# Graph attention followed by a top-3 mixture-of-experts feed-forward layer

A Trainium2 kernel in raw Bass, and a series of changes to it. Each change is traced through the code, then its result is given.

The first phase runs 16 groups of four 128-token tiles as a software pipeline through `stages`: normalisation, attention, routing, and a scatter of each token row into the DRAM `lists` of its three experts, while the expert weights are split into high and low parts in `split_w`. The second phase, `each_tile`, walks 208 list slots and then 64 shared-expert tiles; `sp` loads rows into four `xs` buffers and expert weights into a four-slot `ring`. Tensor transposes, multiplies by the gate-up weights, transposes the hidden rows and multiplies by the down weights, with Scalar and Vector emptying PSUM pairs chosen by `u % 2`. GpSimd reads each row's destination and gate and scatters the results into `routed`; shared tiles later add three routed rows and are stored to `out`. Only counting semaphores order the engines, such as `s_xl` for row loads, `s_w` for weights, `s_dn` for finished products and `s_fin` for finished tiles.

## The inputs

The reference program's inputs, by name, type and shape:

~~~text
x: float32 [64, 128, 256]
adj: int32 [128, 128]
L0_gnn_W: float32 [256, 128]
L0_gnn_a: float32 [2, 128, 1]
L0_ffn_gate_w: float32 [16, 256]
L0_ffn_expert_bias: float32 [16]
L0_ffn_shared_gate_up: float32 [512, 256]
L0_ffn_shared_down: float32 [256, 256]
L0_ffn_expert_gate_up: float32 [16, 512, 256]
L0_ffn_expert_down: float32 [16, 256, 256]
~~~

## The kernel

This version passes the check below. Parts that the changes do not touch are left out, as marked.

~~~python
from contextlib import ExitStack
import concourse.bass as bass
from concourse import mybir
ALU = mybir.AluOpType
ACT = mybir.ActivationFunctionType
AX_X = mybir.AxisListType.X
F32 = mybir.dt.float32
F32R = mybir.dt.float32r
BF16 = mybir.dt.bfloat16
I32 = mybir.dt.int32
U32 = mybir.dt.uint32
P = 128
TILES = 64
TOKENS = TILES * P
D = 256
KD = D // P
O = 128
FF = 256
KF = FF // P
E = 16
TOP = 3
EPS = 1e-5
SLOPE = 0.2
NEG = -1e9
GS = 4
GROUPS = TILES // GS
REGION = TOKENS + P
TAG, GATE = D, D + E
ROW = D + 2 * E
LIST_ROWS = E * REGION + P
NO_ROW = 4 * TOKENS * TOP
SLOTS = (TOKENS * TOP + E * (P - 1)) // P
SLOTS += -SLOTS % 4
WIDE = 2 * FF
WX = KD * WIDE + KF * D
RING = 4
C_ID, C_LOW = 0, P
C_IOTA = 2 * P
C_BASE = C_IOTA + E
C_TAG = C_BASE + E
C_TILE = C_TAG + GS
C_PAD = C_TILE + 2
C_ONE = C_PAD + ROW
C_MOVE = C_ONE + E
C_ALL = C_MOVE + E
LN1_STEPS, ATT_STEPS, X1_STEPS, ROUTE_STEPS, POS_STEPS = 7, 3, 9, 13, 4
GROUP_SCATTERS = GS * TOP
# ... lines 48 to 62 left out
def build(nc, x, adj, w, wt, at, gate_wt, bias, weights, consts, out):
    with ExitStack() as ctx:
        def sb(name, shape, dt):
            return ctx.enter_context(nc.sbuf_tensor(name, shape, dt))
        def sem(name):
            return ctx.enter_context(nc.semaphore(name))
        def wait(eng, s, value):
            if not (isinstance(value, int) and value <= 0):
                eng.wait_ge(s, value)
        def wait_alone(eng, s, value):
            value = value if isinstance(value, int) else eng.to_reg(value)
            eng.wait_ge(s_const, 16 * CONSTS)
            eng.wait_ge(s, value)
        lists = nc.dram_tensor("lists", [LIST_ROWS, ROW], F32).ap()
        split_w = nc.dram_tensor("split_w", [E, P, 2, WX], F32).ap()
        routed = nc.dram_tensor("routed", [TOKENS * TOP, D], F32).ap()
# ... lines 79 to 150 left out
        hid = sb("hid", [P, 2, FF], F32)
        hTh = sb("hTh", [P, 2, KF, P], F32R)
        hTl = sb("hTl", [P, 2, KF, P], F32R)
        ysb = [sb(f"ysb_{i}", [P, D], F32) for i in range(4)]
        yr = ring[:, 0].rearrange("p h c -> p (h c)").bitcast(F32).rearrange("p (u c) -> p u c", u=4)
        bank = [ctx.enter_context(nc.psum_tensor(f"bank{i}", [P, 512], F32)) for i in range(8)]
        p_t = bank[0:2]
        p_h = bank[2:4]
        p_n, p_pt, p_o = bank[4], bank[4], bank[6]
        p_lg = bank[7][:, 0:GS * E]
        p_rk = bank[5][:, 0:GS * E]
        p_xT, p_gu, p_hT, p_y = bank[0:2], bank[2:4], bank[4:6], bank[6:8]
        s_const = sem("const_loaded")
        s_x = [sem(f"x_loaded{i}") for i in range(2)]
        s_wa = sem("wa_product")
        s_prep = sem("vector_prepared")
        s_win = sem("weights_in")
# ... lines 168 to 219 left out
        CONSTS = 7
        xg = x.rearrange("(g j) p d -> g p j d", j=GS)
        def each_group(eng, body):
            for n in range(-4, 2):
                body(n, n % 2, n // 2)
            with eng.Fori(1, (GROUPS - 4) // 2) as i:
                body(2 * i, 0, i)
                body(2 * i + 1, 1, i)
            for n in range(GROUPS - 4, GROUPS):
                body(n, n % 2, n // 2)
        def ahead(n, p, r, lag):
            if isinstance(n, int) and not 0 <= n + lag < GROUPS:
                return None
            return n + lag, (p + lag) % 2, r + (p + lag) // 2
        def stages(eng, *parts):
            def step(n, p, r):
                for lag, part in parts:
                    g = ahead(n, p, r, lag)
                    if g is not None:
                        part(*g)
            each_group(eng, step)
        def each_tile(eng, body):
            total = SLOTS + TILES
            for j in range(0, 8):
                body(j, j % 4, j // 4, True)
            with eng.Fori(2, SLOTS // 4 - 1) as i:
                for u in range(4):
                    body(4 * i + u, u, i, True)
            for j in range(SLOTS - 4, SLOTS + 4):
                body(j, j % 4, j // 4, j < SLOTS)
            with eng.Fori(SLOTS // 4 + 1, total // 4 - 1) as i:
                for u in range(4):
                    body(4 * i + u, u, i, False)
            for j in range(total - 4, total + 1):
                body(j, j % 4, j // 4, False)
        def kind(j, in_b, lag):
            if not isinstance(j, int):
                return "list" if in_b else "shared"
            return "list" if 0 <= j + lag < SLOTS else "shared" if SLOTS <= j + lag < SLOTS + TILES else None
        block = ctx.enter_context(nc.Block())
        @block.sync
        def _(sp):
            for dst, src in ((cs[:], consts), (wts[:], wt), (ats[:], at), (gws[:], gate_wt), (bias_s[:], bias),
                             (adj_i[:], adj), (wext[:, :, 0:O], w)):
                sp.dma_start(dst, src).then_inc(s_const, 16)
            def load_x(c, p, r):
                wait(sp, s_x[p], 16 * r)
                sp.dma_start(X1[:, bass.ds(4 * c, 4), :], xg[bass.ds(c, 1)].squeeze(0)).then_inc(s_x[p], 16)
            def load_weights(m):
                wait(sp, s_wlo, m)
                sp.dma_start(wst[:], weights[bass.ds(m, 1)].squeeze(0)).then_inc(s_win, 16)
            def store_weights(e, p, r):
                sp.wait_ge(s_whi, e + 2)
                sp.wait_ge(s_wlo, e + 2)
                sp.dma_start(split_w[bass.ds(e, 1)].squeeze(0), ring[:, p].bitcast(F32)).then_inc(s_wout[p], 16)
            for c in range(4):
                load_x(c, c % 2, c // 2)
# ... lines 277 to 280 left out
            def expert_weights(n, p, r):
                load_weights(n + 1)
                store_weights(n, p, r)
            stages(sp, (0, expert_weights))
            sp.wait_ge(s_rows, 1)
            pad = cs[:, C_PAD:C_PAD + ROW]
            sp.dma_start(lists[E * REGION:E * REGION + P, :], pad).then_inc(s_pad[0], 16)
            for e in range(0, E, 2):
                c = sp.value_load(counts_i[0:1, e:e + 1], min_val=0, max_val=TOKENS)
                sp.dma_start(lists[bass.ds(c + e * REGION, P), :], pad).then_inc(s_pad[0], 16)
            sp.wait_ge(s_wout[0], 16 * (E // 2))
            sp.wait_ge(s_wout[1], 16 * (E // 2))
            for e in range(RING - 1):
                wait(sp, s_w, 16 * e)
                sp.dma_start(ring[:, e].bitcast(F32), split_w[e]).then_inc(s_w, 16)
            sp.wait_ge(s_scat[0], 16 * GROUP_SCATTERS * (GROUPS // 2))
            sp.wait_ge(s_scat[1], 16 * GROUP_SCATTERS * (GROUPS // 2))
            sp.wait_ge(s_pad[0], 16 * (E // 2 + 1))
            sp.wait_ge(s_pad[1], 16 * (E // 2))
            def load_tile(j, u):
                e = sp.value_load(table[0:1, 0, bass.ds(j, 1)], min_val=0, max_val=E - 1)
                row = sp.value_load(table[0:1, 1, bass.ds(j, 1)], min_val=0, max_val=E * REGION)
                wait(sp, s_tx, j - 3)
                wait(sp, s_dest, j - 3)
                sp.wait_ge(s_w, 16 * (e + 1))
                sp.dma_start(xs[u][:], lists[bass.ds(row, P), :]).then_inc(s_xl[u], 16)
            def next_expert(j):
                first = sp.value_load(table[0:1, 2, bass.ds(j, 1)], min_val=0, max_val=1)
                with sp.If(first == 1):
                    e = sp.value_load(table[0:1, 0, bass.ds(j, 1)], min_val=0, max_val=E - RING)
                    sp.wait_ge(s_dn, j)
                    sp.wait_ge(s_w, 16 * (e + RING - 1))
                    sp.dma_start(ring[:, bass.ds((e + RING - 1) % RING, 1)].squeeze(1).bitcast(F32),
                                 split_w[bass.ds(e + RING - 1, 1)].squeeze(0)).then_inc(s_w, 16)
                with sp.Else():
                    pass
            for j in range(3):
                load_tile(j, j)
            def step_b(j, u, r, in_b):
                ahead = 3
                if isinstance(j, int) and j == 0:
                    sp.wait_ge(s_w, 16 * (RING - 1))
                    sp.dma_start(ring[:, RING - 1].bitcast(F32), split_w[RING - 1]).then_inc(s_w, 16)
                elif kind(j, in_b, 0) == "list":
                    next_expert(j)
                if kind(j, in_b, ahead) == "list":
                    load_tile(j + ahead, (u + ahead) % 4)
                if kind(j, in_b, 0) == "shared":
                    if isinstance(j, int) and j == SLOTS:
                        for i in range(4):
                            sp.wait_ge(s_ys[i], 16 * (SLOTS // 4))
                    wait(sp, s_fin, 2 * (j - SLOTS - 3) - 1)
                    sp.dma_start(yr[:, u], routed_t[bass.ds(j - SLOTS, 1)].squeeze(0)).then_inc(s_yl[u], 16)
                if kind(j, in_b, -4) == "shared":
                    sp.wait_ge(s_fin, 2 * (j - SLOTS - 3))
                    sp.dma_start(out[bass.ds(j - SLOTS - 4, 1)].squeeze(0),
                                 X1[:, bass.ds(j - SLOTS - 4, 1)].squeeze(1)).then_inc(s_store, 16)
            each_tile(sp, step_b)
            for t in range(TILES - 3, TILES):
                sp.wait_ge(s_fin, 2 * t + 2)
                sp.dma_start(out[t], X1[:, t]).then_inc(s_store, 16)
            sp.wait_ge(s_store, 16 * TILES)
        @block.gpsimd
        def _(pool):
            def scatter(a, p, r):
                wait_alone(pool, s_pos, POS_STEPS * a + POS_STEPS)
                for j in range(GS):
                    for k in range(TOP):
                        i = TOP * j + k
                        nc.gpsimd.indirect_dma_start(
                            out=lists, out_offset=bass.IndirectOffsetOnAxis(ap=pos[p][:, i:i + 1], axis=0),
                            in_=x2[p][:, j, :], in_offset=None).then_inc(s_scat[p], 16)
            stages(pool, (0, scatter))
            def take_dest(j, u, r):
                wait_alone(pool, s_xl[u], 16 * r + 16)
                wait(pool, s_ys[u], 16 * r)
                e = pool.value_load(table[0:1, 0, bass.ds(j, 1)], min_val=0, max_val=E - 1)
                nc.gpsimd.tensor_copy(dest[u][:], xs[u][:, bass.ds(e + TAG, 1)])
                nc.gpsimd.tensor_copy(gate_j[u][:], xs[u][:, bass.ds(e + GATE, 1)]).then_inc(s_dest, 1)
            def scatter_y(j, u):
                wait_alone(pool, s_y, j + 1)
                pool.wait_ge(s_dest, j + 1)
                nc.gpsimd.indirect_dma_start(
                    out=routed, out_offset=bass.IndirectOffsetOnAxis(ap=dest[u][:, 0:1], axis=0),
                    in_=ysb[u][:], in_offset=None, bounds_check=TOKENS * TOP - 1,
                    oob_is_err=False).then_inc(s_ys[u], 16)
            def add_routed(t, u, r0):
                pool.wait_ge(s_yl[u], 16 * r0 + 16)
                for k in range(1, TOP):
                    if k > 1:
                        pool.wait_ge(s_acc, (TOP - 1) * t + k - 1)
                    nc.gpsimd.tensor_tensor(yr[:, u, 0:D], yr[:, u, 0:D], yr[:, u, k * D:(k + 1) * D],
                                            ALU.add).then_inc(s_acc, 1)
            pool.wait_ge(s_rows, 1)
            for j in range(2):
                take_dest(j, j, 0)
            def step_b(j, u, r, in_b):
                if kind(j, in_b, 2) == "list":
                    take_dest(j + 2, (u + 2) % 4, r + (u + 2) // 4)
                if kind(j, in_b, -1) == "list":
                    scatter_y(j - 1, (u - 1) % 4)
                if kind(j, in_b, 0) == "shared":
                    add_routed(j - SLOTS, u, r - SLOTS // 4)
            each_tile(pool, step_b)
        @block.scalar
        def _(act):
            nc.scalar.preload_act_table_set("natural_log_exp_and_others")
            act.wait_ge(s_const, 16 * CONSTS)
            def split_high(m, p, r):
                act.wait_ge(s_win, 16 * m + 16)
                if isinstance(m, int) and m == 0:
                    nc.scalar.activation(shared[:, 0], wst[:], ACT.Copy).then_inc(s_whi, 1)
                    return
                wait(act, s_wout[p], 16 * r)
                nc.scalar.activation(ring[:, p, 0], wst[:], ACT.Copy).then_inc(s_whi, 1)
            def guess(steps, ln_steps, count, nw, g):
                act.wait_ge(ln_steps, count)
                nc.scalar.activation(nw[:, 1], nw[:, 0], ACT.Ln).then_inc(steps, 1)
                act.wait_ge(steps, 2 * g + 1)
                nc.scalar.activation(nw[:, 2], nw[:, 1], ACT.Exp, scale=-0.5).then_inc(steps, 1)
            def guess1(g, p, r):
                guess(s_ex1, s_ln1, LN1_STEPS * g + 3, nw1, g)
            def guess2(b, p, r):
                guess(s_ex2, s_x1, X1_STEPS * b + 5, nw2, b)
            def exp_logits(a, p, r):
                act.wait_ge(s_lg, a + 1)
                wait(act, s_rt, ROUTE_STEPS * (a - 1) + 1)
                nc.scalar.activation(ez[:].rearrange("p j e -> p (j e)"), p_lg, ACT.Exp, scale=-1.0).then_inc(s_ez, 1)
            def slope(b, p, r):
                act.wait_ge(s_nb, b + 1)
                nc.scalar.activation(att[:].rearrange("p j n -> p (j n)"), p_n[:], ACT.Copy, scale=SLOPE).then_inc(s_slope, 1)
            def exp_scores(b, p, r):
                act.wait_ge(s_att, ATT_STEPS * b + ATT_STEPS)
                wait(act, s_tp, b)
                for j in range(GS):
                    last = nc.scalar.activation(prob[:, j], att[:, j], ACT.Exp, bias=nmax[:, j:j + 1],
                                                accum_out=psums[:, j:j + 1])
                last.then_inc(s_exp, 1)
            def norm1(c, p, r):
                act.wait_ge(s_ln1, LN1_STEPS * c + LN1_STEPS)
                wait(act, s_t1, c - 1)
                for j in range(GS):
                    last = nc.scalar.activation(xn1[:, p, j], X1[:, bass.ds(4 * c + j, 1)].squeeze(1), ACT.Identity,
                                                bias=ln1[:, p, j, 1:2], scale=ln1[:, p, j, 0:1])
                last.then_inc(s_xn1, 1)
            def copy_probT(b, p, r):
                act.wait_ge(s_tp, b + 1)
                wait(act, s_out, b)
                nc.scalar.activation(probT[:].rearrange("p j e -> p (j e)"), p_pt[:], ACT.Copy).then_inc(s_pT, 1)
            def copy_xnT(c, p, r):
                act.wait_ge(s_t1, c + 1)
                wait(act, s_h, c)
                nc.scalar.activation(xnT[:, 0], p_t[0][:], ACT.Copy)
                nc.scalar.activation(xnT[:, 1], p_t[1][:], ACT.Copy).then_inc(s_xnT, 1)
            def copy_h(c, p, r):
                act.wait_ge(s_h, c + 1)
                wait(act, s_out, c - 1)
                wait(act, s_x1, X1_STEPS * (c - 2) + 2)
                for i in range(2):
                    last = nc.scalar.activation(hsb[:, p, 2 * i:2 * i + 2],
                                                p_h[i][:, 0:2 * (O + 2)].rearrange("p (j n) -> p j n", j=2), ACT.Copy)
                last.then_inc(s_hsb, 1)
            def norm2(b, p, r):
                act.wait_ge(s_x1, X1_STEPS * b + X1_STEPS)
                wait(act, s_scat[p], 16 * GROUP_SCATTERS * r)
                for j in range(GS):
                    t = 4 * b + j
                    last = nc.scalar.activation(x2[p][:, j, 0:D], X1[:, bass.ds(t, 1)].squeeze(1), ACT.Identity,
                                                bias=ln2[:, bass.ds(t, 1), 1], scale=ln2[:, bass.ds(t, 1), 0])
                last.then_inc(s_x2, 1)
            def copy_x2T(b, p, r):
                act.wait_ge(s_t2, b + 1)
                wait(act, s_lg, b)
                nc.scalar.activation(x2T[:, 0], p_t[0][:], ACT.Copy)
                nc.scalar.activation(x2T[:, 1], p_t[1][:], ACT.Copy).then_inc(s_x2T, 1)
            def split_next(n, p, r):
                split_high(n + 1, p, r)
            split_high(0, 0, 0)
            stages(act, (2, slope), (3, norm1), (1, guess2), (3, copy_xnT), (2, exp_scores), (3, copy_h), (2, copy_probT),
                   (1, norm2), (1, copy_x2T), (4, guess1), (0, split_next), (1, exp_logits))
            act.wait_ge(s_rows, 1)
            for e in range(1, E, 2):
                c = act.value_load(counts_i[0:1, e:e + 1], min_val=0, max_val=TOKENS)
                act.dma_start(lists[bass.ds(c + e * REGION, P), :], cs[:, C_PAD:C_PAD + ROW]).then_inc(s_pad[1], 16)
            def tile_high(j, u):
                act.wait_ge(s_tx, j + 1)
                nc.scalar.activation(xTh[:, u % 2].rearrange("p k t -> p (k t)"), p_xT[u % 2][:, 0:D],
                                     ACT.Copy).then_inc(s_xh, 1)
            def hidden_high(j, u):
                act.wait_ge(s_th, j + 1)
                nc.scalar.activation(hTh[:, u % 2].rearrange("p k t -> p (k t)"), p_hT[u % 2][:, 0:FF],
                                     ACT.Copy).then_inc(s_hh, 1)
            def silu(j, u):
                act.wait_ge(s_gu, j + 1)
                nc.scalar.activation(gate[:, u % 2], p_gu[u % 2][:, 0:FF], ACT.Silu).then_inc(s_sg, 1)
            def result(j, u, r):
                act.wait_ge(s_dn, j + 1)
                wait(act, s_ys[u], 16 * r)
                act.wait_ge(s_dest, j + 1)
                nc.scalar.activation(ysb[u][:], p_y[u % 2][:, 0:D], ACT.Copy, scale=gate_j[u][:, 0:1]).then_inc(s_y, 1)
            def norm_shared(j, u):
                t = j - SLOTS
                wait(act, s_tx, j - 3)
                if isinstance(j, int) and j < SLOTS + 4:
                    act.wait_ge(s_dest, j - 3)
                nc.scalar.activation(xs[u][:, 0:D], X1[:, bass.ds(t, 1)].squeeze(1), ACT.Identity,
                                     bias=ln2[:, bass.ds(t, 1), 1], scale=ln2[:, bass.ds(t, 1), 0]).then_inc(s_xsh, 1)
            tile_high(0, 0)
            tile_high(1, 1)
            def step_b(j, u, r, in_b):
                if kind(j, in_b, -1):
                    hidden_high(j - 1, (u - 1) % 4)
                if kind(j, in_b, 3) == "shared":
                    norm_shared(j + 3, (u + 3) % 4)
                if kind(j, in_b, 0):
                    silu(j, u)
                if kind(j, in_b, 2):
                    tile_high(j + 2, (u + 2) % 4)
                if kind(j, in_b, -1) == "list":
                    result(j - 1, (u - 1) % 4, r + (u - 1) // 4)
            each_tile(act, step_b)
        @block.vector
        def _(dve):
            dve.wait_ge(s_const, 16 * CONSTS)
            nc.vector.tensor_copy(low_ones[:, 0:P], cs[:, C_LOW:C_LOW + P])
            nc.vector.memset(low_ones[:, P:2 * P], 1.0)
# ... lines 507 to 512 left out
            nc.vector.tensor_copy(wext[:, :, O:O + 2],
                                  p_h[0][:, 0:2 * KD].rearrange("p (k c) -> p k c", k=KD)).then_inc(s_prep, 1)
            def split_low(m, p):
                dve.wait_ge(s_whi, m + 1)
                first = isinstance(m, int) and m == 0
                dst = shared if first else ring[:, p]
                nc.vector.tensor_tensor(dst[:, 1], wst[:], dst[:, 0].bitcast(F32), ALU.subtract).then_inc(s_wlo, 1)
            def attention(b, p, r):
                dve.wait_ge(s_slope, b + 1)
                at0 = ATT_STEPS * b
                pn = p_n[:].rearrange("p (j n) -> p j n", j=GS)
                nc.vector.tensor_tensor(att[:], att[:], pn, ALU.max).then_inc(s_att, 1)
                dve.wait_ge(s_att, at0 + 1)
                nc.vector.tensor_tensor(att[:], att[:], mask[:].unsqueeze(1).to_broadcast([P, GS, P]),
                                        ALU.add).then_inc(s_att, 1)
                dve.wait_ge(s_att, at0 + 2)
                nc.vector.tensor_reduce(nmax[:], att[:], AX_X, ALU.max, negate=True).then_inc(s_att, 1)
            def stats1(c, p, r):
                wait_alone(dve, s_x[p], 16 * r + 16)
                at0 = LN1_STEPS * c
                for j in range(GS):
                    last = nc.vector.bn_stats(st[:, j], X1[:, bass.ds(4 * c + j, 1)].squeeze(1))
                last.then_inc(s_ln1, 1)
                wait_alone(dve, s_ln1, at0 + 1)
                for j in range(GS):
                    last = nc.vector.bn_aggr(mv[:, j], st[:, j])
                last.then_inc(s_ln1, 1)
                dve.wait_ge(s_ln1, at0 + 2)
                nc.vector.tensor_scalar(nw1[:, 0], mv[:, :, 1], EPS, None, ALU.add).then_inc(s_ln1, 1)
            def newton(steps, at0, nw, mean, scale, shift):
                nc.vector.scalar_tensor_tensor(nw[:, 3], nw[:, 0], -0.5, nw[:, 2], ALU.mult, ALU.mult).then_inc(steps, 1)
                dve.wait_ge(steps, at0 + 1)
                nc.vector.tensor_tensor(nw[:, 4], nw[:, 3], nw[:, 2], ALU.mult).then_inc(steps, 1)
                dve.wait_ge(steps, at0 + 2)
                nc.vector.scalar_tensor_tensor(scale, nw[:, 4], 1.5, nw[:, 2], ALU.add, ALU.mult).then_inc(steps, 1)
                dve.wait_ge(steps, at0 + 3)
                nc.vector.scalar_tensor_tensor(shift, mean, -1.0, scale, ALU.mult, ALU.mult).then_inc(steps, 1)
            def newton1(c, p, r):
                dve.wait_ge(s_ex1, 2 * c + 2)
                wait(dve, s_xn1, c - 1)
                newton(s_ln1, LN1_STEPS * c + 3, nw1, mv[:, :, 0], ln1[:, p, :, 0], ln1[:, p, :, 1])
            def add_graph(b, p, r):
# ... lines 555 to 562 left out
                xh = X1[:, bass.ds(4 * b, GS), O:D]
                nc.vector.tensor_tensor(xh, xh, hsb[:, p, :, 0:O], ALU.add).then_inc(s_x1, 1)
                wait_alone(dve, s_x1, at0 + 2)
                for j in range(GS):
# ... lines 567 to 574 left out
            def newton2(b, p, r):
                dve.wait_ge(s_ex2, 2 * b + 2)
                newton(s_x1, X1_STEPS * b + 5, nw2, mv2[:, :, 0], ln2[:, bass.ds(4 * b, GS), 0],
                       ln2[:, bass.ds(4 * b, GS), 1])
# ... lines 579 to 642 left out
            def split_next(n, p, r):
                split_low(n + 1, p)
# ... lines 645 to 647 left out
            dve.wait_ge(s_cnt, 1)
            nc.vector.tensor_copy(cnt[:], bank[7][:, 0:E]).then_inc(s_tb, 1)
            dve.wait_ge(s_tb, 1)
            nc.vector.tensor_scalar(ntf[:], cnt[:], 1.0 / P, (P - 1) / 2 / P, ALU.mult, ALU.add).then_inc(s_tb, 1)
# ... lines 652 to 680 left out
            nc.vector.tensor_tensor(tv[:, 2], ej[:, 3], ej[:, 6], ALU.mult).then_inc(s_tb, 1)
            dve.wait_ge(s_tb, 10)
            nc.vector.tensor_scalar(tv[:, 1], ej[:, 5], float(E * REGION), None, ALU.min).then_inc(s_tb, 1)
            dve.wait_ge(s_tb, 12)
            nc.vector.tensor_copy(table[:, 0:2].rearrange("p v j -> p (v j)"), bank[6][0:1, :])
            nc.vector.tensor_copy(table[:, 2:4].rearrange("p v j -> p (v j)"), bank[5][0:1, :]).then_inc(s_rows, 1)
            def tile_low(j, u):
                dve.wait_ge(s_xh, j + 1)
                nc.vector.tensor_tensor(xTl[:, u % 2].rearrange("p k t -> p (k t)"), p_xT[u % 2][:, 0:D],
                                        xTh[:, u % 2].rearrange("p k t -> p (k t)").bitcast(F32),
                                        ALU.subtract).then_inc(s_xlo, 1)
            def hidden_low(j, u):
                dve.wait_ge(s_hh, j + 1)
                nc.vector.tensor_tensor(hTl[:, u % 2].rearrange("p k t -> p (k t)"), p_hT[u % 2][:, 0:FF],
                                        hTh[:, u % 2].rearrange("p k t -> p (k t)").bitcast(F32),
                                        ALU.subtract).then_inc(s_hl, 1)
            def multiply(j, u):
                dve.wait_ge(s_sg, j + 1)
                nc.vector.tensor_tensor(hid[:, u % 2], p_gu[u % 2][:, FF:WIDE], gate[:, u % 2],
                                        ALU.mult).then_inc(s_hid, 1)
            def finish(j, u):
                t = j - SLOTS
                xt = X1[:, bass.ds(t, 1)].squeeze(1)
                dve.wait_ge(s_acc, (TOP - 1) * (t + 1))
                dve.wait_ge(s_xsh, t + 1)
                nc.vector.tensor_tensor(xt, yr[:, u, 0:D], xt, ALU.add).then_inc(s_fin, 1)
                dve.wait_ge(s_fin, 2 * t + 1)
                dve.wait_ge(s_dn, j + 1)
                nc.vector.tensor_tensor(xt, p_y[u % 2][:, 0:D], xt, ALU.add).then_inc(s_fin, 1)
            tile_low(0, 0)
            tile_low(1, 1)
            def step_b(j, u, r, in_b):
                if kind(j, in_b, -1):
                    hidden_low(j - 1, (u - 1) % 4)
                if kind(j, in_b, 0):
                    multiply(j, u)
                if kind(j, in_b, 2):
                    tile_low(j + 2, (u + 2) % 4)
                if kind(j, in_b, -1) == "shared":
                    finish(j - 1, (u - 1) % 4)
            each_tile(dve, step_b)
        @block.tensor
        def _(pe):
            pe.wait_ge(s_const, 16 * CONSTS)
            for k in range(KD):
                last = nc.tensor.matmul(p_h[0][:, 2 * k:2 * k + 2], wts[:, k * P:(k + 1) * P], ats[:],
                                        start=True, stop=True)
            last.then_inc(s_wa, 1)
            pe.wait_ge(s_prep, 3)
            def score_sums(b, p, r):
                pe.wait_ge(s_hsb, b + 1)
                wait(pe, s_pT, b)
                for j in range(GS):
                    dst = p_n[:, j * P:(j + 1) * P]
                    nc.tensor.matmul(dst, hsb[:, p, j, O + 1:O + 2].to_broadcast([P, P]), ident, start=True, stop=False)
                    last = nc.tensor.matmul(dst, ident, hsb[:, p, j, O:O + 1].to_broadcast([P, P]),
                                            start=False, stop=True)
                last.then_inc(s_nb, 1)
            def transpose_prob(b, p, r):
                pe.wait_ge(s_exp, b + 1)
                for j in range(GS):
                    last = nc.tensor.transpose(p_pt[:, j * P:(j + 1) * P], prob[:, j], ident)
                last.then_inc(s_tp, 1)
            def transpose_xn1(c, p, r):
                pe.wait_ge(s_xn1, c + 1)
                wait(pe, s_x2T, c - 2)
                wait(pe, s_xnT, c)
                for k in range(KD):
                    for j in range(GS):
                        last = nc.tensor.transpose(p_t[k][:, j * P:(j + 1) * P], xn1[:, p, j, k * P:(k + 1) * P], ident)
                last.then_inc(s_t1, 1)
            def attend(b, p, r):
                pe.wait_ge(s_pT, b + 1)
                wait(pe, s_x1, X1_STEPS * (b - 1) + 2)
                for j in range(GS):
                    last = nc.tensor.matmul(p_o[:, j * O:(j + 1) * O], probT[:, j], hsb[:, p, j, 0:O],
                                            start=True, stop=True)
                last.then_inc(s_out, 1)
            def ranks(a, p, r):
                pe.wait_ge(s_rt, ROUTE_STEPS * a + 8)
                nc.tensor.matmul(p_rk, lower, taken[:].rearrange("p j e -> p (j e)"), start=True, stop=False)
                for j in range(GS - 1):
                    n = GS - 1 - j
                    nc.tensor.matmul(p_rk[:, (j + 1) * E:].rearrange("p (j e) -> p j e", j=n), ones,
                                     taken[:, j:j + 1].to_broadcast([P, n, E]), start=False, stop=False)
                nc.tensor.matmul(p_rk.rearrange("p (j e) -> p j e", j=GS), ones,
                                 before[:, p:p + 1].to_broadcast([P, GS, E]), start=False, stop=True).then_inc(s_rk, 1)
            def project(c, p, r):
                pe.wait_ge(s_xnT, c + 1)
                wait(pe, s_hsb, c)
                for j in range(GS):
                    for k in range(KD):
                        last = nc.tensor.matmul(p_h[j // 2][:, (j % 2) * (O + 2):(j % 2 + 1) * (O + 2)],
                                                xnT[:, k, j * P:(j + 1) * P], wext[:, k],
                                                start=(k == 0), stop=(k == KD - 1))
                last.then_inc(s_h, 1)
            def transpose_x2(b, p, r):
                pe.wait_ge(s_x2, b + 1)
                for k in range(KD):
                    for j in range(GS):
                        last = nc.tensor.transpose(p_t[k][:, j * P:(j + 1) * P], x2[p][:, j, k * P:(k + 1) * P], ident)
                last.then_inc(s_t2, 1)
            def logits(b, p, r):
                pe.wait_ge(s_x2T, b + 1)
                wait(pe, s_ez, b)
                for j in range(GS):
                    for k in range(KD):
                        last = nc.tensor.matmul(p_lg[:, j * E:(j + 1) * E], x2T[:, k, j * P:(j + 1) * P], gws[:, k],
                                                start=(k == 0), stop=(k == KD - 1))
                last.then_inc(s_lg, 1)
# ... lines 791 to 793 left out
            pe.wait_ge(s_pos, POS_STEPS * GROUPS)
            nc.tensor.matmul(bank[7][:, 0:E], ones, before[:, GROUPS % 2], start=True, stop=True).then_inc(s_cnt, 1)
            pe.wait_ge(s_tb, 11)
            for v in range(4):
                for h in range(2):
                    at0 = (v % 2) * 2 * P + h * P
                    last = nc.tensor.matmul(bank[6 - v // 2][0:1, at0:at0 + P], tv[:, v, h:h + 1], ident,
                                            start=True, stop=True)
            last.then_inc(s_tb, 1)
            pe.wait_ge(s_rows, 1)
            def transpose_tile(j, u, r, what):
                if what == "list":
                    pe.wait_ge(s_xl[u], 16 * r + 16)
                else:
                    pe.wait_ge(s_xsh, j - SLOTS + 1)
                for k in range(KD):
                    last = nc.tensor.transpose(p_xT[u % 2][:, k * P:(k + 1) * P], xs[u][:, k * P:(k + 1) * P], ident)
                last.then_inc(s_tx, 1)
            ring_w = ring[:].rearrange("p r h c -> p (r h c)")
            places = [pe.alloc_register(f"place{i}") for i in range(4)]
            def load_place(j, u):
                pe.reg_load(places[u], table[0:1, 3, bass.ds(j, 1)])
            def product(dst, xh, xl, u, what, at0, width, first, last_one):
                if what == "shared":
                    wh, wl = (shared[:, h, at0:at0 + width] for h in range(2))
                else:
                    place = pe.snap(places[u], min_val=0, max_val=(RING - 1) * 2 * WX)
                    wh, wl = (ring_w[:, bass.ds(place + (h * WX + at0), width)] for h in range(2))
                nc.tensor.matmul(dst, xh, wh, start=first, stop=False)
                nc.tensor.matmul(dst, xl, wh, start=False, stop=False)
                return nc.tensor.matmul(dst, xh, wl, start=False, stop=last_one)
            def gate_up(j, u, what, k):
                if k == 0:
                    pe.wait_ge(s_xlo, j + 1)
                last = product(p_gu[u % 2][:, 0:WIDE], xTh[:, u % 2, k], xTl[:, u % 2, k], u, what, k * WIDE, WIDE,
                               k == 0, k == KD - 1)
                if k == KD - 1:
                    last.then_inc(s_gu, 1)
            def transpose_hidden(j, u):
                pe.wait_ge(s_hid, j + 1)
                for k in range(KF):
                    last = nc.tensor.transpose(p_hT[u % 2][:, k * P:(k + 1) * P], hid[:, u % 2, k * P:(k + 1) * P], ident)
                last.then_inc(s_th, 1)
            def down(j, u, what):
                pe.wait_ge(s_hl, j + 1)
                for k in range(KF):
                    last = product(p_y[u % 2][:, 0:D], hTh[:, u % 2, k], hTl[:, u % 2, k], u, what,
                                   KD * WIDE + k * D, D, k == 0, k == KF - 1)
                last.then_inc(s_dn, 1)
            load_place(0, 0)
            transpose_tile(0, 0, 0, "list")
            transpose_tile(1, 1, 0, "list")
            def step_b(j, u, r, in_b):
                what = kind(j, in_b, 0)
                if what:
                    gate_up(j, u, what, 0)
                if kind(j, in_b, -1):
                    transpose_hidden(j - 1, (u - 1) % 4)
                if what:
                    gate_up(j, u, what, 1)
                if kind(j, in_b, 2):
                    transpose_tile(j + 2, (u + 2) % 4, r + (u + 2) // 4, kind(j, in_b, 2))
                if kind(j, in_b, 1) == "list":
                    load_place(j + 1, (u + 1) % 4)
                if kind(j, in_b, -1):
                    down(j - 1, (u - 1) % 4, kind(j, in_b, -1))
            each_tile(pe, step_b)
def kernel(x, adj, L0_gnn_W, L0_gnn_a, L0_ffn_gate_w, L0_ffn_expert_bias, L0_ffn_shared_gate_up,
           L0_ffn_shared_down, L0_ffn_expert_gate_up, L0_ffn_expert_down):
    import numpy as np
    import concourse.bacc as bacc
    from concourse.bass_utils import run_bass_kernel_spmd
    def chunks(a):
        n, kp, m = a.shape
        return a.reshape(n, kp // P, P, m).transpose(0, 2, 1, 3).reshape(n, P, -1)
    gate_up = np.concatenate([np.asarray(L0_ffn_shared_gate_up)[None], np.asarray(L0_ffn_expert_gate_up)])
    down = np.concatenate([np.asarray(L0_ffn_shared_down)[None], np.asarray(L0_ffn_expert_down)])
    weights = np.concatenate([chunks(gate_up.transpose(0, 2, 1)), chunks(down.transpose(0, 2, 1))], axis=2)
    w = np.asarray(L0_gnn_W)
    arrays = {
        "x": np.asarray(x),
        "adj": np.asarray(adj),
        "w": chunks(w[None])[0].reshape(P, KD, O),
        "wt": w.T,
        "at": np.asarray(L0_gnn_a)[:, :, 0].T,
        "gate_wt": chunks(np.asarray(L0_ffn_gate_w).T[None])[0].reshape(P, KD, E),
        "bias": np.broadcast_to(np.asarray(L0_ffn_expert_bias), (P, E)),
        "weights": weights,
        "consts": constants(),
    }
    arrays = {f"in_{k}": np.ascontiguousarray(v) for k, v in arrays.items()}
    nc = bacc.Bacc("TRN2", target_bir_lowering=False, num_devices=1)
    aps = [nc.dram_tensor(k, v.shape, mybir.dt.from_np(v.dtype), kind="ExternalInput").ap() for k, v in arrays.items()]
    out = nc.dram_tensor("out_0", (TILES, P, D), F32, kind="ExternalOutput").ap()
    build(nc, *aps, out)
    r = run_bass_kernel_spmd(nc, [arrays], core_ids=[0])
    return r.results[0]["out_0"]
~~~

## The check

Each version is built for the chip and then run in the instruction-level simulator with its race detector on. The run must end, and the outputs must be finite and agree with the reference within bounds. A version can fail by a data race (a PSUM bank conflict among them), a semaphore race, a deadlock, NaN or inf, wrong values, a read of memory that it has not written, or a refusal by the build. The simulator fills memory that was never written with NaN and refuses most reads of bytes that still belong to an earlier tile.

## Change 1, to the kernel above

~~~diff
--- before.py
+++ after.py
@@ -297,12 +297,12 @@
             sp.wait_ge(s_scat[1], 16 * GROUP_SCATTERS * (GROUPS // 2))
             sp.wait_ge(s_pad[0], 16 * (E // 2 + 1))
             sp.wait_ge(s_pad[1], 16 * (E // 2))
+            first_row = sp.alloc_register("first_row")
             def load_tile(j, u):
-                e = sp.value_load(table[0:1, 0, bass.ds(j, 1)], min_val=0, max_val=E - 1)
-                row = sp.value_load(table[0:1, 1, bass.ds(j, 1)], min_val=0, max_val=E * REGION)
+                sp.reg_load(first_row, table[0:1, 1, bass.ds(j, 1)])
+                row = sp.snap(first_row, min_val=0, max_val=E * REGION)
                 wait(sp, s_tx, j - 3)
                 wait(sp, s_dest, j - 3)
-                sp.wait_ge(s_w, 16 * (e + 1))
                 sp.dma_start(xs[u][:], lists[bass.ds(row, P), :]).then_inc(s_xl[u], 16)
             def next_expert(j):
                 first = sp.value_load(table[0:1, 2, bass.ds(j, 1)], min_val=0, max_val=1)
@@ -372,13 +372,12 @@
                     nc.gpsimd.tensor_tensor(yr[:, u, 0:D], yr[:, u, 0:D], yr[:, u, k * D:(k + 1) * D],
                                             ALU.add).then_inc(s_acc, 1)
             pool.wait_ge(s_rows, 1)
-            for j in range(2):
-                take_dest(j, j, 0)
+            take_dest(0, 0, 0)
             def step_b(j, u, r, in_b):
-                if kind(j, in_b, 2) == "list":
-                    take_dest(j + 2, (u + 2) % 4, r + (u + 2) // 4)
                 if kind(j, in_b, -1) == "list":
                     scatter_y(j - 1, (u - 1) % 4)
+                if kind(j, in_b, 1) == "list":
+                    take_dest(j + 1, (u + 1) % 4, r + (u + 1) // 4)
                 if kind(j, in_b, 0) == "shared":
                     add_routed(j - SLOTS, u, r - SLOTS // 4)
             each_tile(pool, step_b)
@@ -684,6 +683,9 @@
             dve.wait_ge(s_tb, 12)
             nc.vector.tensor_copy(table[:, 0:2].rearrange("p v j -> p (v j)"), bank[6][0:1, :])
             nc.vector.tensor_copy(table[:, 2:4].rearrange("p v j -> p (v j)"), bank[5][0:1, :]).then_inc(s_rows, 1)
+            def weights_in(j):
+                e = dve.value_load(table[0:1, 0, bass.ds(j, 1)], min_val=0, max_val=E - 1)
+                dve.wait_ge(s_w, 16 * (e + 1))
             def tile_low(j, u):
                 dve.wait_ge(s_xh, j + 1)
                 nc.vector.tensor_tensor(xTl[:, u % 2].rearrange("p k t -> p (k t)"), p_xT[u % 2][:, 0:D],
@@ -707,13 +709,17 @@
                 dve.wait_ge(s_fin, 2 * t + 1)
                 dve.wait_ge(s_dn, j + 1)
                 nc.vector.tensor_tensor(xt, p_y[u % 2][:, 0:D], xt, ALU.add).then_inc(s_fin, 1)
+            weights_in(0)
             tile_low(0, 0)
+            weights_in(1)
             tile_low(1, 1)
             def step_b(j, u, r, in_b):
                 if kind(j, in_b, -1):
                     hidden_low(j - 1, (u - 1) % 4)
                 if kind(j, in_b, 0):
                     multiply(j, u)
+                if kind(j, in_b, 2) == "list":
+                    weights_in(j + 2)
                 if kind(j, in_b, 2):
                     tile_low(j + 2, (u + 2) % 4)
                 if kind(j, in_b, -1) == "shared":
~~~

The change moves the `s_w` wait from `load_tile` to a new Vector function `weights_in`, reads the list row through register `first_row`, and runs `take_dest` one tile ahead, after `scatter_y`. Two things are to be checked: whether the `table` copies have completed before `weights_in(0)` loads from `table`, and whether `s_xlo` orders every `gate_up` read of `ring` after the `s_w` count its expert needs.

The two Vector `tensor_copy` calls fill `table`, and the second raises `s_rows`. Tensor, GpSimd and `sp` each wait for `s_rows` at 1 before they load from it. On Vector the next thing that executes is `weights_in(0)`, whose `dve.value_load(table[0:1, 0, bass.ds(j, 1)], ...)` fills a sequencer register to form a wait count. The Trainium skill's PSUM page says that the sequencer waits only until earlier engine instructions are dispatched, not until they complete. Its VectorE page also asks for a semaphore between a Vector write and a Vector read of it. No wait stands between copies and load, so row 0 of `table` is read before the first copy has written it.

For `s_w`, `weights_in(j)` precedes `tile_low(j)` in Vector order, and `gate_up` waits for `s_xlo` at j + 1. `sp` issues each weight load only after the earlier counts are complete, so 16 * (e + 1) means expert e has landed. That place would hold, but the load for tile 0 comes first and reads unwritten bytes.

Verdict: it reads memory that it has not written, or goes out of bounds.

Result: the version read memory that it had not written, or went out of bounds.

~~~text
RuntimeError: Attempt to read data for sbuf tensor table (id: 11) accessed memory that's uninitialized
~~~

## Change 2, to the kernel above

This one passes the check and is taken as given; a later change starts from it.

~~~diff
--- before.py
+++ after.py
@@ -240,9 +240,9 @@
             each_group(eng, step)
         def each_tile(eng, body):
             total = SLOTS + TILES
-            for j in range(0, 8):
+            for j in range(0, 4):
                 body(j, j % 4, j // 4, True)
-            with eng.Fori(2, SLOTS // 4 - 1) as i:
+            with eng.Fori(1, SLOTS // 4 - 1) as i:
                 for u in range(4):
                     body(4 * i + u, u, i, True)
             for j in range(SLOTS - 4, SLOTS + 4):
@@ -298,11 +298,7 @@
             sp.wait_ge(s_pad[0], 16 * (E // 2 + 1))
             sp.wait_ge(s_pad[1], 16 * (E // 2))
             def load_tile(j, u):
-                e = sp.value_load(table[0:1, 0, bass.ds(j, 1)], min_val=0, max_val=E - 1)
                 row = sp.value_load(table[0:1, 1, bass.ds(j, 1)], min_val=0, max_val=E * REGION)
-                wait(sp, s_tx, j - 3)
-                wait(sp, s_dest, j - 3)
-                sp.wait_ge(s_w, 16 * (e + 1))
                 sp.dma_start(xs[u][:], lists[bass.ds(row, P), :]).then_inc(s_xl[u], 16)
             def next_expert(j):
                 first = sp.value_load(table[0:1, 2, bass.ds(j, 1)], min_val=0, max_val=1)
@@ -318,13 +314,15 @@
                 load_tile(j, j)
             def step_b(j, u, r, in_b):
                 ahead = 3
+                if kind(j, in_b, ahead) == "list":
+                    wait(sp, s_tx, j)
+                    wait(sp, s_dest, j)
+                    load_tile(j + ahead, (u + ahead) % 4)
                 if isinstance(j, int) and j == 0:
                     sp.wait_ge(s_w, 16 * (RING - 1))
                     sp.dma_start(ring[:, RING - 1].bitcast(F32), split_w[RING - 1]).then_inc(s_w, 16)
                 elif kind(j, in_b, 0) == "list":
                     next_expert(j)
-                if kind(j, in_b, ahead) == "list":
-                    load_tile(j + ahead, (u + ahead) % 4)
                 if kind(j, in_b, 0) == "shared":
                     if isinstance(j, int) and j == SLOTS:
                         for i in range(4):
@@ -372,13 +370,12 @@
                     nc.gpsimd.tensor_tensor(yr[:, u, 0:D], yr[:, u, 0:D], yr[:, u, k * D:(k + 1) * D],
                                             ALU.add).then_inc(s_acc, 1)
             pool.wait_ge(s_rows, 1)
-            for j in range(2):
-                take_dest(j, j, 0)
+            take_dest(0, 0, 0)
             def step_b(j, u, r, in_b):
-                if kind(j, in_b, 2) == "list":
-                    take_dest(j + 2, (u + 2) % 4, r + (u + 2) // 4)
                 if kind(j, in_b, -1) == "list":
                     scatter_y(j - 1, (u - 1) % 4)
+                if kind(j, in_b, 1) == "list":
+                    take_dest(j + 1, (u + 1) % 4, r + (u + 1) // 4)
                 if kind(j, in_b, 0) == "shared":
                     add_routed(j - SLOTS, u, r - SLOTS // 4)
             each_tile(pool, step_b)
~~~

## Change 3, to the kernel above

~~~diff
--- before.py
+++ after.py
@@ -806,57 +806,54 @@
                     pe.wait_ge(s_xl[u], 16 * r + 16)
                 else:
                     pe.wait_ge(s_xsh, j - SLOTS + 1)
+                wait(pe, s_xlo, j - 1)
                 for k in range(KD):
                     last = nc.tensor.transpose(p_xT[u % 2][:, k * P:(k + 1) * P], xs[u][:, k * P:(k + 1) * P], ident)
                 last.then_inc(s_tx, 1)
-            ring_w = ring[:].rearrange("p r h c -> p (r h c)")
-            places = [pe.alloc_register(f"place{i}") for i in range(4)]
-            def load_place(j, u):
-                pe.reg_load(places[u], table[0:1, 3, bass.ds(j, 1)])
-            def product(dst, xh, xl, u, what, at0, width, first, last_one):
+            def expert(j, what):
                 if what == "shared":
-                    wh, wl = (shared[:, h, at0:at0 + width] for h in range(2))
-                else:
-                    place = pe.snap(places[u], min_val=0, max_val=(RING - 1) * 2 * WX)
-                    wh, wl = (ring_w[:, bass.ds(place + (h * WX + at0), width)] for h in range(2))
-                nc.tensor.matmul(dst, xh, wh, start=first, stop=False)
-                nc.tensor.matmul(dst, xl, wh, start=False, stop=False)
-                return nc.tensor.matmul(dst, xh, wl, start=False, stop=last_one)
-            def gate_up(j, u, what, k):
-                if k == 0:
-                    pe.wait_ge(s_xlo, j + 1)
-                last = product(p_gu[u % 2][:, 0:WIDE], xTh[:, u % 2, k], xTl[:, u % 2, k], u, what, k * WIDE, WIDE,
-                               k == 0, k == KD - 1)
-                if k == KD - 1:
-                    last.then_inc(s_gu, 1)
+                    return shared[:, 0], shared[:, 1]
+                e = pe.value_load(table[0:1, 0, bass.ds(j, 1)], min_val=0, max_val=E - 1)
+                pe.wait_ge(s_w, 16 * (e + 1))
+                slot = bass.ds(e % RING, 1)
+                return ring[:, slot, 0].squeeze(1), ring[:, slot, 1].squeeze(1)
+            def products(dst, xh, xl, wh, wl, width, at0, n):
+                for k in range(n):
+                    cols = slice(at0 + k * width, at0 + (k + 1) * width)
+                    nc.tensor.matmul(dst, xh[:, k], wh[:, cols], start=(k == 0), stop=False)
+                    nc.tensor.matmul(dst, xh[:, k], wl[:, cols], start=False, stop=False)
+                    last = nc.tensor.matmul(dst, xl[:, k], wh[:, cols], start=False, stop=(k == n - 1))
+                return last
+            def gate_up(j, u, what):
+                wh, wl = expert(j, what)
+                pe.wait_ge(s_xlo, j + 1)
+                wait(pe, s_hid, j - 1)
+                products(p_gu[u % 2][:, 0:WIDE], xTh[:, u % 2], xTl[:, u % 2], wh, wl, WIDE, 0, KD).then_inc(s_gu, 1)
             def transpose_hidden(j, u):
                 pe.wait_ge(s_hid, j + 1)
+                wait(pe, s_hl, j - 1)
                 for k in range(KF):
                     last = nc.tensor.transpose(p_hT[u % 2][:, k * P:(k + 1) * P], hid[:, u % 2, k * P:(k + 1) * P], ident)
                 last.then_inc(s_th, 1)
-            def down(j, u, what):
+            def down(j, u, what, before_that):
+                wh, wl = expert(j, what)
                 pe.wait_ge(s_hl, j + 1)
-                for k in range(KF):
-                    last = product(p_y[u % 2][:, 0:D], hTh[:, u % 2, k], hTl[:, u % 2, k], u, what,
-                                   KD * WIDE + k * D, D, k == 0, k == KF - 1)
-                last.then_inc(s_dn, 1)
-            load_place(0, 0)
+                if before_that == "list":
+                    wait(pe, s_y, j - 1)
+                elif before_that == "shared":
+                    wait(pe, s_fin, 2 * (j - 1 - SLOTS))
+                products(p_y[u % 2][:, 0:D], hTh[:, u % 2], hTl[:, u % 2], wh, wl, D, KD * WIDE, KF).then_inc(s_dn, 1)
             transpose_tile(0, 0, 0, "list")
             transpose_tile(1, 1, 0, "list")
             def step_b(j, u, r, in_b):
-                what = kind(j, in_b, 0)
-                if what:
-                    gate_up(j, u, what, 0)
                 if kind(j, in_b, -1):
                     transpose_hidden(j - 1, (u - 1) % 4)
-                if what:
-                    gate_up(j, u, what, 1)
+                if kind(j, in_b, 0):
+                    gate_up(j, u, kind(j, in_b, 0))
                 if kind(j, in_b, 2):
                     transpose_tile(j + 2, (u + 2) % 4, r + (u + 2) // 4, kind(j, in_b, 2))
-                if kind(j, in_b, 1) == "list":
-                    load_place(j + 1, (u + 1) % 4)
                 if kind(j, in_b, -1):
-                    down(j - 1, (u - 1) % 4, kind(j, in_b, -1))
+                    down(j - 1, (u - 1) % 4, kind(j, in_b, -1), kind(j, in_b, -3))
             each_tile(pe, step_b)
 def kernel(x, adj, L0_gnn_W, L0_gnn_a, L0_ffn_gate_w, L0_ffn_expert_bias, L0_ffn_shared_gate_up,
            L0_ffn_shared_down, L0_ffn_expert_gate_up, L0_ffn_expert_down):
~~~

The change rewrites the Tensor engine's expert products to pick the `ring` slot from `table` by `e % RING`, waits there on `s_w`, joins `gate_up` into one call, and adds waits before PSUM reuse. Two things are to be checked: whether `expert` yields the right slot within the engine's registers, and whether each added wait is met by work independent of later Tensor instructions.

`sp` puts expert e into `ring` slot `e % RING`: slots 0 to 3 first, then `(e + RING - 1) % RING`. `expert` picks that slot after `pe.wait_ge(s_rows, 1)`. The columns are 0 to 1023 for two gate-up blocks of 512 and 1024 to 1535 for two down blocks of 256, exactly `WX`. Each loaded index is last used by the `products` call after it. Tensor makes two such loads per list step, where `sp` already makes four in the kernel above, and the four `places` registers go. Slot and registers fit.

At step j, `transpose_hidden(j - 1)` wants `s_hl` at j - 2, which `down(j - 3)` already awaited. `gate_up(j)` wants `s_hid` at j - 1, below the j just awaited. `transpose_tile(j + 2)` wants `s_xlo` at j + 1, just awaited by `gate_up(j)`. `load_tile` awaited the same `s_w` count before it raised `s_xl`. `down(j - 1)` wants `result(j - 3)` or `finish(j - 3)`; these need `down(j - 3)`, issued at step j - 2. No added wait needs a later Tensor instruction.

Verdict: it passes the check.

Result: the version passed the check.

## Change 4, on top of change 2

This one passes the check and is taken as given; later changes start from it.

~~~diff
--- before.py
+++ after.py
@@ -240,9 +240,9 @@
             each_group(eng, step)
         def each_tile(eng, body):
             total = SLOTS + TILES
-            for j in range(0, 4):
+            for j in range(0, 8):
                 body(j, j % 4, j // 4, True)
-            with eng.Fori(1, SLOTS // 4 - 1) as i:
+            with eng.Fori(2, SLOTS // 4 - 1) as i:
                 for u in range(4):
                     body(4 * i + u, u, i, True)
             for j in range(SLOTS - 4, SLOTS + 4):
@@ -297,8 +297,12 @@
             sp.wait_ge(s_scat[1], 16 * GROUP_SCATTERS * (GROUPS // 2))
             sp.wait_ge(s_pad[0], 16 * (E // 2 + 1))
             sp.wait_ge(s_pad[1], 16 * (E // 2))
+            first_row = sp.alloc_register("first_row")
             def load_tile(j, u):
-                row = sp.value_load(table[0:1, 1, bass.ds(j, 1)], min_val=0, max_val=E * REGION)
+                sp.reg_load(first_row, table[0:1, 1, bass.ds(j, 1)])
+                row = sp.snap(first_row, min_val=0, max_val=E * REGION)
+                wait(sp, s_tx, j - 3)
+                wait(sp, s_dest, j - 3)
                 sp.dma_start(xs[u][:], lists[bass.ds(row, P), :]).then_inc(s_xl[u], 16)
             def next_expert(j):
                 first = sp.value_load(table[0:1, 2, bass.ds(j, 1)], min_val=0, max_val=1)
@@ -314,15 +318,13 @@
                 load_tile(j, j)
             def step_b(j, u, r, in_b):
                 ahead = 3
-                if kind(j, in_b, ahead) == "list":
-                    wait(sp, s_tx, j)
-                    wait(sp, s_dest, j)
-                    load_tile(j + ahead, (u + ahead) % 4)
                 if isinstance(j, int) and j == 0:
                     sp.wait_ge(s_w, 16 * (RING - 1))
                     sp.dma_start(ring[:, RING - 1].bitcast(F32), split_w[RING - 1]).then_inc(s_w, 16)
                 elif kind(j, in_b, 0) == "list":
                     next_expert(j)
+                if kind(j, in_b, ahead) == "list":
+                    load_tile(j + ahead, (u + ahead) % 4)
                 if kind(j, in_b, 0) == "shared":
                     if isinstance(j, int) and j == SLOTS:
                         for i in range(4):
@@ -681,6 +683,9 @@
             dve.wait_ge(s_tb, 12)
             nc.vector.tensor_copy(table[:, 0:2].rearrange("p v j -> p (v j)"), bank[6][0:1, :])
             nc.vector.tensor_copy(table[:, 2:4].rearrange("p v j -> p (v j)"), bank[5][0:1, :]).then_inc(s_rows, 1)
+            def weights_in(j):
+                e = dve.value_load(table[0:1, 0, bass.ds(j, 1)], min_val=0, max_val=E - 1)
+                dve.wait_ge(s_w, 16 * (e + 1))
             def tile_low(j, u):
                 dve.wait_ge(s_xh, j + 1)
                 nc.vector.tensor_tensor(xTl[:, u % 2].rearrange("p k t -> p (k t)"), p_xT[u % 2][:, 0:D],
@@ -693,6 +698,7 @@
                                         ALU.subtract).then_inc(s_hl, 1)
             def multiply(j, u):
                 dve.wait_ge(s_sg, j + 1)
+                wait(dve, s_th, j - 1)
                 nc.vector.tensor_tensor(hid[:, u % 2], p_gu[u % 2][:, FF:WIDE], gate[:, u % 2],
                                         ALU.mult).then_inc(s_hid, 1)
             def finish(j, u):
@@ -726,7 +732,7 @@
             pe.wait_ge(s_prep, 3)
             def score_sums(b, p, r):
                 pe.wait_ge(s_hsb, b + 1)
-                wait(pe, s_pT, b)
+                wait(pe, s_att, ATT_STEPS * (b - 1) + 2)
                 for j in range(GS):
                     dst = p_n[:, j * P:(j + 1) * P]
                     nc.tensor.matmul(dst, hsb[:, p, j, O + 1:O + 2].to_broadcast([P, P]), ident, start=True, stop=False)
~~~

## Change 5, on top of change 4

~~~diff
--- before.py
+++ after.py
@@ -238,6 +238,7 @@
                     if g is not None:
                         part(*g)
             each_group(eng, step)
+        DRAIN = 3
         def each_tile(eng, body):
             total = SLOTS + TILES
             for j in range(0, 8):
@@ -250,7 +251,7 @@
             with eng.Fori(SLOTS // 4 + 1, total // 4 - 1) as i:
                 for u in range(4):
                     body(4 * i + u, u, i, False)
-            for j in range(total - 4, total + 1):
+            for j in range(total - 4, total + DRAIN):
                 body(j, j % 4, j // 4, False)
         def kind(j, in_b, lag):
             if not isinstance(j, int):
@@ -321,10 +322,10 @@
                 if isinstance(j, int) and j == 0:
                     sp.wait_ge(s_w, 16 * (RING - 1))
                     sp.dma_start(ring[:, RING - 1].bitcast(F32), split_w[RING - 1]).then_inc(s_w, 16)
-                elif kind(j, in_b, 0) == "list":
-                    next_expert(j)
                 if kind(j, in_b, ahead) == "list":
                     load_tile(j + ahead, (u + ahead) % 4)
+                if kind(j, in_b, 0) == "list" and not (isinstance(j, int) and j < 3):
+                    next_expert(j - 2)
                 if kind(j, in_b, 0) == "shared":
                     if isinstance(j, int) and j == SLOTS:
                         for i in range(4):
@@ -372,14 +373,13 @@
                     nc.gpsimd.tensor_tensor(yr[:, u, 0:D], yr[:, u, 0:D], yr[:, u, k * D:(k + 1) * D],
                                             ALU.add).then_inc(s_acc, 1)
             pool.wait_ge(s_rows, 1)
-            take_dest(0, 0, 0)
             def step_b(j, u, r, in_b):
-                if kind(j, in_b, -1) == "list":
-                    scatter_y(j - 1, (u - 1) % 4)
-                if kind(j, in_b, 1) == "list":
-                    take_dest(j + 1, (u + 1) % 4, r + (u + 1) // 4)
-                if kind(j, in_b, 0) == "shared":
-                    add_routed(j - SLOTS, u, r - SLOTS // 4)
+                if kind(j, in_b, -3) == "list":
+                    scatter_y(j - 3, (u - 3) % 4)
+                if kind(j, in_b, 0) == "list":
+                    take_dest(j, u, r)
+                if kind(j, in_b, -3) == "shared":
+                    add_routed(j - 3 - SLOTS, (u - 3) % 4, r + (u - 3) // 4 - SLOTS // 4)
             each_tile(pool, step_b)
         @block.scalar
         def _(act):
@@ -487,6 +487,8 @@
             tile_high(0, 0)
             tile_high(1, 1)
             def step_b(j, u, r, in_b):
+                if kind(j, in_b, -3) == "list":
+                    result(j - 3, (u - 3) % 4, r + (u - 3) // 4)
                 if kind(j, in_b, -1):
                     hidden_high(j - 1, (u - 1) % 4)
                 if kind(j, in_b, 3) == "shared":
@@ -495,8 +497,6 @@
                     silu(j, u)
                 if kind(j, in_b, 2):
                     tile_high(j + 2, (u + 2) % 4)
-                if kind(j, in_b, -1) == "list":
-                    result(j - 1, (u - 1) % 4, r + (u - 1) // 4)
             each_tile(act, step_b)
         @block.vector
         def _(dve):
@@ -698,7 +698,6 @@
                                         ALU.subtract).then_inc(s_hl, 1)
             def multiply(j, u):
                 dve.wait_ge(s_sg, j + 1)
-                wait(dve, s_th, j - 1)
                 nc.vector.tensor_tensor(hid[:, u % 2], p_gu[u % 2][:, FF:WIDE], gate[:, u % 2],
                                         ALU.mult).then_inc(s_hid, 1)
             def finish(j, u):
@@ -710,17 +709,22 @@
                 dve.wait_ge(s_fin, 2 * t + 1)
                 dve.wait_ge(s_dn, j + 1)
                 nc.vector.tensor_tensor(xt, p_y[u % 2][:, 0:D], xt, ALU.add).then_inc(s_fin, 1)
+            dve.wait_ge(s_rows, 1)
+            weights_in(0)
             tile_low(0, 0)
+            weights_in(1)
             tile_low(1, 1)
             def step_b(j, u, r, in_b):
+                if kind(j, in_b, -3) == "shared":
+                    finish(j - 3, (u - 3) % 4)
                 if kind(j, in_b, -1):
                     hidden_low(j - 1, (u - 1) % 4)
                 if kind(j, in_b, 0):
                     multiply(j, u)
+                if kind(j, in_b, 2) == "list":
+                    weights_in(j + 2)
                 if kind(j, in_b, 2):
                     tile_low(j + 2, (u + 2) % 4)
-                if kind(j, in_b, -1) == "shared":
-                    finish(j - 1, (u - 1) % 4)
             each_tile(dve, step_b)
         @block.tensor
         def _(pe):
@@ -732,7 +736,7 @@
             pe.wait_ge(s_prep, 3)
             def score_sums(b, p, r):
                 pe.wait_ge(s_hsb, b + 1)
-                wait(pe, s_att, ATT_STEPS * (b - 1) + 2)
+                wait(pe, s_pT, b)
                 for j in range(GS):
                     dst = p_n[:, j * P:(j + 1) * P]
                     nc.tensor.matmul(dst, hsb[:, p, j, O + 1:O + 2].to_broadcast([P, P]), ident, start=True, stop=False)
@@ -854,12 +858,12 @@
                     transpose_hidden(j - 1, (u - 1) % 4)
                 if what:
                     gate_up(j, u, what, 1)
+                if kind(j, in_b, -2):
+                    down(j - 2, (u - 2) % 4, kind(j, in_b, -2))
                 if kind(j, in_b, 2):
                     transpose_tile(j + 2, (u + 2) % 4, r + (u + 2) // 4, kind(j, in_b, 2))
                 if kind(j, in_b, 1) == "list":
                     load_place(j + 1, (u + 1) % 4)
-                if kind(j, in_b, -1):
-                    down(j - 1, (u - 1) % 4, kind(j, in_b, -1))
             each_tile(pe, step_b)
 def kernel(x, adj, L0_gnn_W, L0_gnn_a, L0_ffn_gate_w, L0_ffn_expert_bias, L0_ffn_shared_gate_up,
            L0_ffn_shared_down, L0_ffn_expert_gate_up, L0_ffn_expert_down):
~~~

The change delays `down`, `result`, `finish`, `scatter_y`, `add_routed` and `next_expert`, extends `each_tile` to `total + DRAIN`, calls `weights_in`, and changes the waits of `multiply` and `score_sums`. Two things are to be checked: whether each tile of `out` is stored once, with `16 * TILES` on `s_store` covering every store, and whether `p_y[u % 2]` has been read before a later `down` overwrites it.

`each_tile` now ends with `range(total - 4, total + DRAIN)`; with `SLOTS` 208 and `total` 272, j reaches 274. On `sp`, the branch `kind(j, in_b, -4) == "shared"` stores tile j - 212, so the steps store tiles 0 to 62. The tail `for t in range(TILES - 3, TILES)` stores 61, 62 and 63 again or anew: 66 stores for 64 tiles. Tile 61 leaves at j = 273 after `s_fin` at 124, then at t = 61 after the same 124, with no `s_store` wait between. The Trainium skill's DMA page says that one queue does not order two DMAs' writes. Both copy the same finished `X1` rows, so a chip would keep the right bytes there; the race rule is broken. The final wait is a second fault, 1024 against 1056 increments, but it comes later.

`down(m)` waits for `s_hl` at m + 1. `hidden_high(m)` stands behind `result(m - 2)` on Scalar, and `hidden_low(m)` behind `finish(m - 2)` on Vector, both strict FIFO. `p_y[u % 2]` is safe; `out[61]` is written twice, unordered.

Verdict: it fails with a data race.

Result: the version failed with a data race.

~~~text
RaceCondition: Single-core race (core 0)
WRITE(out_0) without proper synchronization with prior op WRITE(out_0) that updates stored to 992, but this WRITE only waited on stored >= 928. Both are SDMA packets (numbered per (queue, engine) ring, over the whole run, in the order their producers registered them): prior is packets on HWDGE queue of SP (qSPDynamicHW) engines 0,1,2,3,4,5,6,7,8,9,10,11,12,13,14,15 (#414 on engine 0); current is packets on HWDGE queue of SP (qSPDynamicHW) engines 0,1,2,3,4,5,6,7,8,9,10,11,12,13,14,15 (#416 on engine 0): same ring (engine 0), but no packet from #414 up to (not including) #416 carries DMB or WB, [cut]
[cut]
~~~
